# A change to a kernel

A Trainium2 kernel in raw Bass. Each change is traced through the code before it is run; then its result is given, and at the end why.

## The inputs

From the reference program:

~~~python
kernel_name = 'mk_macaron_d2_jaxref_r8_4f1001'
~~~

The reference program's inputs, by name, type and shape:

~~~text
L0_attn_hidden_states: float32 [4, 1024, 256]
L0_attn_Wq: float32 [2048, 256]
L0_attn_bq: float32 [2048]
L0_attn_Wk: float32 [512, 256]
L0_attn_bk: float32 [512]
L0_attn_Wv: float32 [512, 256]
L0_attn_bv: float32 [512]
L0_attn_Wo: float32 [256, 2048]
L0_ffn_weight: float32 [256, 256]
L0_ffn_bias: float32 [256]
L1_attn_w_qkv: float32 [256, 6144]
L1_attn_w_out: float32 [2048, 256]
L1_ffn_Wr: float32 [256, 1]
L1_ffn_br: float32 [1]
L1_ffn_W1: float32 [256, 1024]
L1_ffn_b1: float32 [1024]
L1_ffn_W2: float32 [1024, 256]
L1_ffn_b2: float32 [256]
~~~

## The kernel

This version passes the check below. Parts that the changes do not touch are left out, as marked.

~~~python
import concourse.bass as bass
from concourse import mybir
from contextlib import ExitStack
F32 = mybir.dt.float32
F32R = mybir.dt.float32r
BF16 = mybir.dt.bfloat16
ALU = mybir.AluOpType
ACT = mybir.ActivationFunctionType
AX = mybir.AxisListType
P = 128
B, S, D = 4, 1024, 256
KT = D // P
TB = S // P
NT = B * TB
H, HD = 16, 128
KVH = 4
GQ = H // KVH
CH = 512
# ... lines 19 to 23 left out
MAGIC = 1.5 * 2.0 ** 23
# ... lines 25 to 33 left out
class Shared:
    def __init__(self, nc, ctx):
        def sb(name, shape, dt):
            return ctx.enter_context(nc.sbuf_tensor(name, shape, dt))
# ... lines 38 to 52 left out
    def sem(self, name):
        self.sems.append(self.nc.alloc_semaphore(name=name))
        return self.sems[-1]
# ... lines 56 to 59 left out
def setup_phase(nc, sh, x_in, w_in, bias_in):
    with ExitStack() as ctx:
        def sb(name, shape, dt):
            return ctx.enter_context(nc.sbuf_tensor(name, shape, dt))
# ... lines 64 to 68 left out
        wq = sb("qw_int", [P, KT, D], BF16)
# ... lines 70 to 82 left out
        def _(pool):
            nc.gpsimd.memset(sh.ident[:], 0.0).then_inc(s_id, 1)
            pool.wait_ge(s_id, 1)
            nc.gpsimd.affine_select(out=sh.ident[:], in_=sh.ident[:], compare_op=ALU.not_equal, fill=1.0,
                                    base=0, pattern=[[-1, P]], channel_multiplier=1).then_inc(s_id, 1)
# ... lines 88 to 122 left out
def aggregate(nc, dve, sh, s_mv, g, n=TB, lo=0):
# ... lines 124 to 139 left out
def quant_ffn_phase(nc, sh, tag, batches):
    G = TB
    with ExitStack() as ctx:
        def sb(name, shape, dt):
            return ctx.enter_context(nc.sbuf_tensor(f"{tag}_{name}", shape, dt))
# ... lines 145 to 195 left out
        def _(pool):
# ... lines 197 to 205 left out
            def add(g):
# ... lines 207 to 221 left out
        def _(act):
            def convert(g, first):
# ... lines 224 to 227 left out
                for j in range(G + 1):
                    if j < G:
                        nc.scalar.activation(qm[:, j, :], xn[:, j, :], ACT.Copy, scale=rec[:, j:j + 1],
                                             bias=MAGIC).then_inc(s_qm, 1)
# ... lines 232 to 268 left out
def ln_rstd(nc, pool, sh, ln, g, n=TB, lo=0):
# ... lines 270 to 275 left out
PAIR = 2 * D
# ... lines 277 to 289 left out
class Plan:
    def __init__(self, begin, end, rows, chain, tail):
        self.rows = rows
        self.at, self.first, self.last = {}, {}, {}
        t = begin
        for kind, b, earliest in chain:
# ... lines 296 to 303 left out
        for kind, b in tail:
# ... lines 305 to 324 left out
    def job(self, t):
        if t not in self.at:
            return None
        kind, b, s = self.at[t]
        if s not in STEPS[kind][0]:
            return None
        name, part = STEPS[kind][0][s]
        return name, self.no[kind, b], part
# ... lines 333 to 335 left out
        if kind in HIGHS:
# ... lines 337 to 339 left out
        self.taker.append((kind in ACT_TAKES, counts[key]))
    def made(self, kind, v, part):
        return self.place[kind, v, part] + 1
class Chain:
    def __init__(self, nc, sh, sb):
        def region(name, width):
            base = nc.sbuf_base
            plain = sb(name, [P, width], F32)
# ... lines 348 to 362 left out
        self.before = sb("before", [P, P], F32)
# ... lines 364 to 375 left out
        self.zero, self.one = self.cols[:, 0:1], self.cols[:, 1:2]
        self.tiles = r1[:].rearrange("p (t d) -> p t d", t=TB)
        self.xs = r1[:, 0:2 * PAIR].rearrange("p (a d) -> p a d", a=2)
# ... lines 379 to 389 left out
    def begin(self, sh, tag, plan, ps_job, tile):
        def sem(name):
            return sh.sem(f"{tag}_{name}")
        self.plan, self.ps_job, self.tile = plan, ps_job, tile
        self.ln = Ln(sh, tag)
        self.made, self.high, self.taken, self.took = (sem(n) for n in ("made", "high", "taken", "took"))
        self.xs_set, self.w_hi, self.w_lo = sem("xs"), sem("w_hi"), sem("w_lo")
        self.q_xn, self.q_amax, self.q_sc, self.q_rec, self.q_qm, self.q_qb, self.q_bias, self.q_add = (
            sem(f"q_{n}") for n in ("xn", "amax", "scale", "rec", "qm", "qb", "bias", "add"))
        self.f_xn, self.f_dot, self.f_l, self.f_half, self.f_add, self.f_nm, self.f_e, self.f_cmp = (
            sem(f"f_{n}") for n in ("xn", "dot", "l", "half", "add", "nm", "e", "cmp"))
        self.f_part, self.f_rank, self.f_hot, self.f_sel, self.f_es, self.f_zs, self.f_zi, self.f_wt = (
            sem(f"f_{n}") for n in ("part", "rank", "hot", "sel", "es", "zs", "zi", "wt"))
        self.f_g, self.f_gh, self.f_gl, self.f_oh = (sem(f"f_{n}") for n in ("g", "gh", "gl", "oh"))
        self.f_ol = sem("f_ol")
# ... lines 405 to 427 left out
        kind, b, s = c.plan.at[t]
        for part, steps in ((W1, W1_STEPS), (W2, W2_STEPS)):
# ... lines 430 to 438 left out
def split_mlp(nc, pool, c, part, v, src):
    hi, lo = weight_unit(c, part, v)
    f, m = v // 8, v % 8 // 2
    if part == W1:
        pool.wait_ge(c.made, c.plan.made("G", f, 0) if m < 2 else c.plan.made("M1", f, m - 2))
    else:
        pool.wait_ge(c.made, c.plan.made("HX", f, 1) if m == 0 else c.plan.made("M2", f, m - 1))
    n = mlp_split(part, v)
    nc.gpsimd.tensor_tensor(hi, src, c.zero.to_broadcast([P, D]), ALU.add).then_inc(c.w_hi, 1)
    pool.wait_ge(c.w_hi, n)
    nc.gpsimd.tensor_tensor(lo, src, hi.bitcast(F32), ALU.subtract).then_inc(c.w_lo, 1)
    pool.wait_ge(c.w_lo, n)
def pool_constants(nc, pool, c, s_const):
# ... lines 452 to 454 left out
    nc.gpsimd.iota(c.r2[:, 0:P].bitcast(mybir.dt.int32), pattern=[[1, P]], base=0, channel_multiplier=0).then_inc(s_const, 1)
# ... lines 456 to 461 left out
def pool_background(nc, pool, sh, c, t):
    if t not in c.plan.at:
        return
    kind, b, s = c.plan.at[t]
# ... lines 466 to 468 left out
    if kind in QUANT:
        if s == 6:
            pool.wait_ge(c.q_xn, TB * (n + 1))
            at = c.group(b, 0, TB)
            nc.gpsimd.tensor_tensor(at, at, sh.bias_half[:].unsqueeze(1).to_broadcast([P, TB, D]), ALU.add).then_inc(c.q_bias, 1)
        if 14 <= s < 18:
# ... lines 475 to 478 left out
            nc.gpsimd.tensor_tensor(at, at, c.half, ALU.add).then_inc(c.q_add, 1)
    if kind in ROUTED and s in HALVES:
# ... lines 481 to 483 left out
        nc.gpsimd.tensor_tensor(at, c.half, at, ALU.add).then_inc(c.f_add, 1)
def act_evict(nc, act, c, t):
    if not c.plan.job(t - 1):
        return
    kind, v, part = c.plan.job(t - 1)
    if kind in ("QP", "M2", "SC"):
        return
    act.wait_ge(c.made, c.plan.made(kind, v, part))
# ... lines 492 to 498 left out
    elif kind == "R":
        nc.scalar.activation(c.row[:, part * CH:(part + 1) * CH], src[:], ACT.Copy).then_inc(c.took, 1)
# ... lines 501 to 508 left out
    else:
        if part:
            act.wait_ge(c.f_gl, 2 * v + 1)
        for j in range(4):
            last = nc.scalar.activation(c.g[:, j, :], src[:, j * P:(j + 1) * P], ACT.Gelu,
                                        bias=c.b1[:, 4 * part + j:4 * part + j + 1])
# ... lines 515 to 518 left out
def act_background(nc, act, c, t):
    if t not in c.plan.at:
        return
    kind, b, s = c.plan.at[t]
    n = c.plan.no[kind, b]
    if kind in QUANT:
        if s in (8, 10):
            if s == 8:
                act.wait_ge(c.q_rec, n + 1)
            for j in range(s // 2 * 4 - 16, s // 2 * 4 - 12):
                nc.scalar.activation(c.tiles[:, j, :], c.tiles[:, j, :], ACT.Copy, scale=c.rec[:, j:j + 1],
                                     bias=MAGIC).then_inc(c.q_qm, 1)
        if s in (9, 11):
            lo = 4 * (s == 11)
            act.wait_ge(c.q_qm, TB * n + lo + 4)
            nc.scalar.activation(c.qb[:, lo:lo + 4, :], c.tiles[:, lo:lo + 4, :], ACT.Copy, bias=-MAGIC).then_inc(c.q_qb, 1)
    if kind in ROUTED:
# ... lines 536 to 541 left out
        if s == 14:
            act.wait_ge(c.f_nm, n + 1)
            nc.scalar.activation(c.ex[:], c.logit[:], ACT.Exp, bias=c.peak[:, 0:1]).then_inc(c.f_e, 1)
# ... lines 545 to 547 left out
def dve_evict(nc, dve, sh, c, t):
    if not c.plan.job(t - 1):
        return
    kind, v, part = c.plan.job(t - 1)
    b = c.plan.at[t - 1][1]
    if kind in ACT_TAKES:
        return
    src = c.bank(kind, v, part)
    if kind in ("X", "G"):
        dve.wait_ge(c.high, c.plan.high[kind, v, part])
    else:
        dve.wait_ge(c.made, c.plan.made(kind, v, part))
# ... lines 560 to 566 left out
    elif kind == "X":
        at_ = (slice(None), v % 2, slice(None), slice(PAIR // 2 * part, PAIR // 2 * (part + 1)))
        nc.vector.tensor_tensor(c.xl[at_], src[:].rearrange("p (k t) -> p k t", k=KT), c.xh[at_].bitcast(F32),
                                ALU.subtract).then_inc(c.taken, 1)
    elif kind == "G":
        nc.vector.tensor_reduce(c.zsum[:, 0:1], src[:, D:D + TB], AX.X, ALU.add).then_inc(c.f_zs, 1)
        nc.vector.tensor_tensor(c.fl, src[:, 0:D].rearrange("p (k t) -> p k t", k=KT), c.fh.bitcast(F32),
                                ALU.subtract).then_inc(c.taken, 1)
# ... lines 575 to 578 left out
    elif kind == "M2":
        if part:
            dve.wait_ge(c.taken, c.plan.by_dve["M2", v, part - 1])
        nc.vector.tensor_tensor(c.o[:], src[:, 0:D], c.o[:] if part else c.b2[:], ALU.add).then_inc(c.taken, 1)
# ... lines 583 to 618 left out
def dve_background(nc, dve, sh, c, t):
    if t not in c.plan.at:
        return
    kind, b, s = c.plan.at[t]
# ... lines 623 to 627 left out
    if kind == "X" and 4 <= s < 8:
        part = s - 4
        if part >= 2:
            dve.wait_ge(c.made, c.plan.made("X", n, part - 2))
        for j in range(2):
            layernorm_tile(nc, sh, c.xs[:, part % 2, j * D:(j + 1) * D], c.x(b, 2 * part + j), 2 * part + j).then_inc(c.xs_set, 1)
    if kind in QUANT:
# ... lines 635 to 647 left out
    if kind in ROUTED:
# ... lines 649 to 656 left out
        if s == 9:
            dve.wait_ge(c.f_dot, TB * n + TB)
            nc.vector.tensor_scalar(c.logit[:], c.logit[:], c.br[:, 0:1], None, ALU.add).then_inc(c.f_l, 1)
# ... lines 660 to 665 left out
        if s == 26:
            dve.wait_ge(c.f_cmp, 23 * n + 23)
            nc.vector.tensor_tensor(c.part_rank[:], c.higher[:, 0], c.higher[:, 1], ALU.add).then_inc(c.f_part, 1)
            dve.wait_ge(c.f_part, n + 1)
            nc.vector.tensor_tensor(c.rank[:], c.part_rank[:], c.higher[:, 2], ALU.add).then_inc(c.f_rank, 1)
# ... lines 671 to 679 left out
        if s in (38, 40):
            i = (s - 38) // 2
            dve.wait_ge(c.f_gh, 2 * n + i + 1)
            nc.vector.tensor_tensor(c.gl[:, 4 * i:4 * i + 4, :], c.g, c.gh[:, 4 * i:4 * i + 4, :].bitcast(F32),
                                    ALU.subtract).then_inc(c.f_gl, 1)
        if s == 49:
            dve.wait_ge(c.f_oh, n + 1)
            nc.vector.tensor_tensor(c.ofl, c.o[:], c.ofh.bitcast(F32), ALU.subtract).then_inc(c.f_ol, 1)
def pe_background(nc, pe, sh, c, t):
    if not c.plan.job(t):
        return
    kind, v, part = c.plan.job(t)
# ... lines 692 to 751 left out
    last.then_inc(c.made, 1)
# ... lines 753 to 756 left out
PK = 2 * HD
KROW = 2 * PK + 2
N_STEPS = {6: 0, 8: 1, 10: 2, 12: 3}
def linear_rows():
    rows = {}
# ... lines 762 to 772 left out
        for s, part in N_STEPS.items():
            rows.setdefault(LOOP * (b - 1) + s, []).append(("N", b, part))
    return rows
def linear_attention_phase(nc, sh, c, a):
    rows = linear_rows()
# ... lines 778 to 780 left out
    made, high, by_dve = plan.made, plan.high, plan.by_dve
    kv_time = {}
    for t in range(BEGIN, END):
        for kind, v, part in rows.get(t, []):
            if kind == "KV":
                kv_time[t] = len(kv_time), v, part
    made_time = {}
    for t in range(BEGIN, END + LAG):
        for kind, v, part in rows.get(t, []):
            if kind == "MADE":
                made_time[t] = 2 * v + part
    with ExitStack() as ctx:
        def sb(name, shape, dt):
            return ctx.enter_context(nc.sbuf_tensor(f"li_{name}", shape, dt))
        def pair(name, shape):
            return sb(f"{name}_hi", shape, F32R), sb(f"{name}_lo", shape, F32R)
        def sem(name):
            return sh.sem(f"li_{name}")
        KV = KVH * HD
        xh, xl, w_raw = c.xh, c.xl, c.tiles.rearrange("p t d -> p (t d)")
        xs = sb("xn", [P, PAIR], F32)
        wh, wl = pair("wkv", [P, KT, 2 * KV])
        bkv = sb("bkv", [P, 2 * KV], F32)
        z = sb("z", [P, 3, 2 * PK], F32)
        ekk = sb("ekk", [P, 2, PK], F32)
        f = sb("f", [P, 2, CH], F32)
        ph, pl = pair("phi", [P, LAG + 1, CH])
        kvh, kvl = pair("kv", [P, TB, KROW])
# ... lines 809 to 819 stand in the diff
        raw = sb("raw", [P, 2, D], F32)
        ps_q = [ctx.enter_context(nc.psum_tensor(f"li_ps_q{i}", [P, CH], F32)) for i in range(2)]
        ps_y = ctx.enter_context(nc.psum_tensor("li_ps_y", [P, TC, CH], F32))
        ps_job = [ctx.enter_context(nc.psum_tensor(f"li_ps_job{i}", [P, CH], F32)) for i in range(2)]
        c.begin(sh, "lc", plan, ps_job, lambda b: TB * b)
# ... lines 825 to 834 stand in the diff
        s_split = sem("split")
        block = ctx.enter_context(nc.Block())
        def q_step(t):
            return 0 <= t < END
        def y_step(t):
            return LAG <= t < END + LAG
        def x_tile_of(m, j):
# ... lines 842 to 847 left out
        def old_sums(eng, v):
            if v:
                eng.wait_ge(c.made, made("SUM", 2 * v - 1, 0))
        @block.sync
        def _(sp):
            sp.dma_start(bkv[:], a["lin_kv_b"].partition_broadcast(P)).then_inc(s_w, 16)
            sp.dma_start(w_raw, a["lin_kv_w"]).then_inc(s_w, 16)
            sp.dma_start(c.wr[:], a["router_w"].partition_broadcast(P)).then_inc(s_small, 16)
            sp.dma_start(c.br[:], a["router_b"].partition_broadcast(P)).then_inc(s_small, 16)
            sp.dma_start(c.b1[:], a["mlp_b1"]).then_inc(s_small, 16)
# ... lines 858 to 880 stand in the diff
                    sp.dma_start(raw[:, n % 2, :], mlp_source(a, part, v)).then_inc(s_raw[n % 2], 16)
                    n += 1
        @block.gpsimd
        def _(pool):
            pool_constants(nc, pool, c, s_const)
            n = 0
            def split_wq(hh):
                par = hh % 2
# ... lines 889 to 906 stand in the diff
                    pool.wait_ge(s_ph, k + 1)
                    nc.gpsimd.tensor_tensor(pl[:, k % (LAG + 1), :], f[:, k % 2, :], ph[:, k % (LAG + 1), :].bitcast(F32),
                                            ALU.subtract).then_inc(s_pl, 1)
                if y_step(t - 1):
                    m = t - 1 - LAG
                    pool.wait_ge(s_y3, m + 1)
                    x = x_tile_of(m, 3)
                    nc.gpsimd.tensor_tensor(x, ybuf[:, m % 2, :], x, ALU.add).then_inc(s_x3, 1)
# ... lines 915 to 925 stand in the diff
                for part, v in mlp_pieces(c, t):
                    pool.wait_ge(s_raw[n % 2], 16 * (n // 2) + 16)
                    split_mlp(nc, pool, c, part, v, raw[:, n % 2, :])
                    nc.gpsimd.sem_inc(s_split, 1)
                    n += 1
                if t - LOOP * (t // LOOP) == 3 and t // LOOP + 1 < B:
                    ln_rstd(nc, pool, sh, ln, t // LOOP + 1, TB, TB)
                pool_background(nc, pool, sh, c, t)
        @block.scalar
        def _(act):
            def evict(t):
                for kind, v, part in rows.get(t - 1, []):
                    if kind == "KV":
                        continue
                    act.wait_ge(c.made, made(kind, v, part))
# ... lines 941 to 944 left out
                    elif kind == "SUM":
                        g = v % KVH
                        nc.scalar.activation(kvs[:, g % 2, :], src[:, (g % 2) * HD:(g % 2 + 1) * HD], ACT.Copy).then_inc(s_kvs, 1)
                        nc.scalar.activation(mh[:, GQ * g:GQ * (g + 1), D:MW], src[:, PK:PK + 2].unsqueeze(1).to_broadcast([P, GQ, 2]),
                                             ACT.Copy).then_inc(c.high, 1)
                    elif kind == "TURN":
                        nc.scalar.activation(kvTh[:, v % 2, :], src[:, 0:HD], ACT.Copy).then_inc(c.high, 1)
                    else:
                        at = GQ * (v % KVH) + 2 * part
# ... lines 954 to 957 left out
            act.wait_ge(s_const, 7)
            for t in range(TB):
                nc.scalar.activation(kvh[:, t, 2 * PK:KROW], c.one.to_broadcast([P, 2]), ACT.Copy).then_inc(s_ones, 1)
                nc.scalar.activation(kvl[:, t, 2 * PK:KROW], c.zero.to_broadcast([P, 2]), ACT.Copy).then_inc(s_ones, 1)
            act.wait_ge(s_small, 64)
            for t in range(BEGIN, plan.end):
                evict(t)
# ... lines 965 to 975 stand in the diff
                    act.wait_ge(s_y, t - LAG + 1)
                    nc.scalar.activation(norm[:], ps_y[:, :, D], ACT.Copy, bias=ATT_EPS).then_inc(s_norm, 1)
                if t - 1 in kv_time:
                    k, v, i = kv_time[t - 1]
                    act.wait_ge(c.taken, by_dve["KV", v, i])
                    nc.scalar.activation(ekk[:, k % 2, :], z[:, k % 3, 0:PK], ACT.Relu, scale=-1.0).then_inc(s_ek, 1)
                    act.wait_ge(s_ek, 2 * k + 1)
                    nc.scalar.activation(ekk[:, k % 2, :], ekk[:, k % 2, :], ACT.Exp, scale=-1.0).then_inc(s_ek, 1)
                if t - 2 in kv_time:
                    k, v, i = kv_time[t - 2]
                    act.wait_ge(s_phik, k + 1)
                    if i == 0:
                        old_sums(act, v)
                    nc.scalar.activation(kvh[:, i, 0:2 * PK], z[:, k % 3, :], ACT.Copy).then_inc(s_kvh, 1)
                if q_step(t):
                    act.wait_ge(s_f, t + 1)
                    nc.scalar.activation(ph[:, t % (LAG + 1), :], f[:, t % 2, :], ACT.Copy).then_inc(s_ph, 1)
                if y_step(t):
                    m = t - LAG
                    act.wait_ge(s_rn, m + 1)
# ... lines 996 to 1005 stand in the diff
        @block.vector
        def _(dve):
            def evict(t):
                for kind, v, part in rows.get(t - 1, []):
                    src = c.bank(kind, v, part)
                    if kind == "KV":
                        k = kv_time[t - 1][0]
# ... lines 1013 to 1019 stand in the diff
                    dve.wait_ge(c.high, high[kind, v, part])
                    if kind == "N":
                        at = (slice(None), v % 2, slice(None), slice(2 * P * part, 2 * P * (part + 1)))
                        nc.vector.tensor_tensor(xl[at], src[:].rearrange("p (k t) -> p k t", k=KT), xh[at].bitcast(F32),
                                                ALU.subtract).then_inc(c.taken, 1)
                    elif kind == "SUM":
                        at = (slice(None), slice(GQ * (v % KVH), GQ * (v % KVH + 1)), slice(D, MW))
                        nc.vector.tensor_tensor(ml[at], src[:, PK:PK + 2].unsqueeze(1).to_broadcast([P, GQ, 2]),
                                                mh[at].bitcast(F32), ALU.subtract).then_inc(c.taken, 1)
                    elif kind == "TURN":
                        nc.vector.tensor_tensor(kvTl[:, v % 2, :], src[:, 0:HD], kvTh[:, v % 2, :].bitcast(F32),
                                                ALU.subtract).then_inc(c.taken, 1)
                    else:
                        at = (slice(None), slice(GQ * (v % KVH) + 2 * part, GQ * (v % KVH) + 2 * part + 2), slice(0, D))
                        nc.vector.tensor_tensor(ml[at], src[:].rearrange("p (a d) -> p a d", a=2), mh[at].bitcast(F32),
                                                ALU.subtract).then_inc(c.taken, 1)
            def normalise(t):
                b, s = t // LOOP + 1, t % LOOP
                if b >= B:
# ... lines 1039 to 1047 left out
                if s + 1 in N_STEPS:
# ... lines 1049 to 1051 left out
                    if part:
                        dve.wait_ge(c.made, made("N", b, part - 1))
                    elif b:
                        dve.wait_ge(c.made, made("N", b - 1, 3))
                    for j in range(2):
                        layernorm_tile(nc, sh, xs[:, j * D:(j + 1) * D], sh.x[:, b * TB + 2 * part + j, :],
                                       TB + 2 * part + j).then_inc(s_xs, 1)
            dve.wait_ge(s_wh, 1)
            nc.vector.tensor_tensor(wl[:].rearrange("p a b -> p (a b)"), w_raw, wh[:].rearrange("p a b -> p (a b)").bitcast(F32), ALU.subtract).then_inc(s_wl, 1)
            dve.wait_ge(s_small, 64)
            dve.wait_ge(s_const, 7)
            for t in range(BEGIN, plan.end):
                evict(t)
                dve_evict(nc, dve, sh, c, t)
                if t - 2 in kv_time:
                    k = kv_time[t - 2][0]
                    dve.wait_ge(s_ek, 2 * k + 2)
                    zk = z[:, k % 3, 0:PK]
# ... lines 1070 to 1076 stand in the diff
                    dve.wait_ge(s_norm, m + 1)
                    if m:
                        dve.wait_ge(s_y3, m)
                    nc.vector.reciprocal(rnorm[:], norm[:]).then_inc(s_rn, 1)
                    dve.wait_ge(s_rn, m + 1)
# ... lines 1082 to 1092 stand in the diff
        def _(pe):
            def job(kind, v, part):
                out = claim(pe, c, kind, v, part)
                if kind == "N":
                    pe.wait_ge(s_xs, TB * v + 2 * part + 2)
                    for j in range(2):
                        for k in range(KT):
                            last = nc.tensor.transpose(out[:, k * 2 * P + j * P:k * 2 * P + (j + 1) * P],
                                                       xs[:, j * D + k * P:j * D + (k + 1) * P], sh.ident[:])
                elif kind == "KV":
                    b, p = divmod(v, 2)
                    if p == 0 and part == 0:
                        pe.wait_ge(c.taken, by_dve["N", b, 3])
                    ts, ws = slice(part * P, (part + 1) * P), slice(p * 2 * PK, (p + 1) * 2 * PK)
                    for k in range(KT):
                        last = split3(nc, out[:], xh[:, b % 2, k, ts], xl[:, b % 2, k, ts], wh[:, k, ws], wl[:, k, ws],
# ... lines 1109 to 1115 stand in the diff
                                      start=(t == 0), stop=(t == TB - 1))
                elif kind == "TURN":
                    pe.wait_ge(s_kvs, v + 1)
# ... lines 1119 to 1125 stand in the diff
            pe.wait_ge(s_wl, 1)
# ... lines 1127 to 1134 stand in the diff
                    for k in range(KT):
                        ws = slice(k * HD, (k + 1) * HD)
# ... lines 1137 to 1145 stand in the diff
                    pe.wait_ge(s_pl, m + 1)
                    if m % 4 == 0:
                        pe.wait_ge(c.taken, by_dve["MADE", m // LOOP * KVH + head // GQ, head // 2 % 2])
                    for j in range(TC):
                        if m and j < 3:
                            pe.wait_ge(s_x, 3 * (m - 1) + j + 1)
                        elif m:
                            pe.wait_ge(s_y3, m)
                        ts = slice(j * P, (j + 1) * P)
# ... lines 1155 to 1160 stand in the diff
XS = 3
def head_jobs(u):
    own, nxt, last = 0 <= u < UNITS, u + 1 < UNITS, u >= 1
    if u < 0:
        return [(0, "K", 0, 0, False), (1, "K", 0, 1, False), (4, "V", 0, 0, False), (5, "Q", 0, 0, False),
                (6, "V", 0, 1, False), (7, "Q", 0, 1, False)]
    rows = []
    if nxt:
        rows += [(0, "K", u + 1, 0, False), (1, "K", u + 1, 1, False)]
    if u % 2 == 0 and own and u:
        rows += [(1, "V", u // 2, 1, True)]
    if last:
        rows += [(2, "Y", u - 1, 0, False), (3, "Y", u - 1, 1, False)]
    if u % 2 == 0 and own:
        rows += [(4, "V", u // 2, 2, False)]
    if nxt:
        rows += [(5, "Q", u + 1, 0, False)]
    if u % 2 == 0 and own:
        rows += [(5, "V", u // 2, 3, True)]
    if last:
        rows += [(6, "Y", u - 1, 2, False)]
    if u % 2 and nxt:
        rows += [(6, "V", (u + 1) // 2, 0, True)]
    if last:
        rows += [(7, "Y", u - 1, 3, False)]
    if nxt:
        rows += [(7, "Q", u + 1, 1, False)]
    return rows
def attention_rows(heads, t):
    rows = []
# ... lines 1191 to 1195 left out
def attention_phase(nc, sh, c, a, out):
# ... lines 1197 to 1201 left out
    made, high, by_dve, by_act = plan.made, plan.high, plan.by_dve, plan.by_act
    w_in = a["attn_w"]
    with ExitStack() as ctx:
        def sb(name, shape, dt):
            return ctx.enter_context(nc.sbuf_tensor(f"at_{name}", shape, dt))
        def pair(name, shape):
            return sb(f"{name}_hi", shape, F32R), sb(f"{name}_lo", shape, F32R)
        def sem(name):
            return sh.sem(f"at_{name}")
# ... lines 1211 to 1215 left out
        kh, kl = pair("k", [P, 2, S])
        vh, vl = pair("v", [P, TB, 3, HD])
# ... lines 1218 to 1227 left out
        s_spill, s_back = sem("spill"), sem("back")
        s_raw = [sem(f"raw{i}") for i in range(RING)]
        s_wh, s_split = [sem(f"wh{i}") for i in range(4)], sem("split")
        s_w = [sem(f"w{i}") for i in range(4)]
        s_score, s_max, s_exp, s_rinv = (sem(n) for n in ("score", "max", "exp", "rinv"))
        s_pT, s_ph, s_pl = (sem(n) for n in ("pT", "ph", "pl"))
        s_o, s_oh, s_ol = (sem(n) for n in ("o", "oh", "ol"))
        s_out = sem("out")
# ... lines 1236 to 1238 left out
        def ready(dve, kind, b):
            if kind == "QB" and b == 3:
                dve.wait_ge(s_back, 16)
            if kind == "FB":
                dve.wait_ge(c.taken, by_dve["Y", b * H + H - 1, 3])
# ... lines 1244 to 1268 left out
        def _(sp):
            ov = out.rearrange("(t p) d -> p t d", p=P)
            def store(b, lo, hi):
                sp.dma_start(ov[:, b * TB + lo:b * TB + hi, :], c.group(b, lo, hi)).then_inc(s_out, 16)
            sp.dma_start(ov[:, 3 * TB:4 * TB, :], sh.x[:, XS * TB:, :]).then_inc(s_spill, 16)
            n = 0
            for t in range(plan.begin, plan.end):
                for part, v in pieces(t):
                    if n >= RING:
                        sp.wait_ge(s_split, n - RING + 1)
                    sp.dma_start(raw[:, n % RING, :], piece_source(part, v)).then_inc(s_raw[n % RING], 16)
                    n += 1
                for b in range(B - 1):
                    if t == plan.last["FB", b]:
                        sp.wait_ge(c.taken, by_dve["SC", plan.no["FB", b], 3])
                        store(b, 0, TB)
                if t == plan.last["FB", 0] + 1:
                    sp.wait_ge(s_spill, 16)
                    sp.wait_ge(s_out, 16)
                    sp.dma_start(c.group(3, 0, TB), ov[:, 3 * TB:4 * TB, :]).then_inc(s_back, 16)
            for j in range(TB // 2):
                sp.wait_ge(c.taken, by_dve["SC", plan.no["FB", 3], j])
                store(3, 2 * j, 2 * j + 2)
            sp.wait_ge(s_out, 16 * (B - 1 + TB // 2))
        @block.gpsimd
        def _(pool):
# ... lines 1295 to 1297 left out
            def split(part, v):
# ... lines 1299 to 1304 left out
                if part == WV:
                    hi, lo = (w[:, :, (v % 2) * HD:(v % 2 + 1) * HD] for w in (wvh, wvl))
                    src, none = src.rearrange("p (k d) -> p k d", k=KT), nil3
                    if v >= 2:
                        pool.wait_ge(c.made, made("V", v // 2 - 1, 3))
                else:
                    at = min(part, 2)
                    hi, lo = wh[:, at, :], wl[:, at, :]
                    if v >= 1:
                        kind, last = {WK: ("K", 1), WQ: ("Q", 1), WO: ("Y", 3)}[part]
                        pool.wait_ge(c.made, made(kind, v - 1, last))
                nc.gpsimd.tensor_tensor(hi, src, none, ALU.add).then_inc(s_wh[part], 1)
                pool.wait_ge(s_wh[part], v + 1)
                nc.gpsimd.tensor_tensor(lo, src, hi.bitcast(F32), ALU.subtract).then_inc(s_w[part], 1)
# ... lines 1319 to 1326 left out
        def _(act):
# ... lines 1328 to 1331 left out
            def job_high(u, slot, late=False):
                for at, kind, v, part, behind in heads[u]:
                    if kind == "Y" or behind != late or slot not in (None, at + late):
                        continue
                    act.wait_ge(c.made, made(kind, v, part))
                    src = c.bank(kind, v, part)[:]
                    if kind == "K":
                        nc.scalar.activation(kh[:, v % 2, part * CH:(part + 1) * CH], src, ACT.Copy).then_inc(c.high, 1)
                    elif kind == "Q":
                        nc.scalar.activation(qh[:, part * CH:(part + 1) * CH], src, ACT.Copy, scale=SC).then_inc(c.high, 1)
# ... lines 1342 to 1375 left out
        def _(dve):
            def probT_low(u, i, half):
                dve.wait_ge(s_ph, 2 * TB * u + 2 * i + half + 1)
                at = (slice(None), i // TC, slice(4 * half, 4 * half + 4), slice((i % TC) * P, (i % TC + 1) * P))
                nc.vector.tensor_tensor(pl[at], ps_t[:], ph[at].bitcast(F32), ALU.subtract).then_inc(s_pl, 1)
            def job_low(u, slot, late=False):
                for at, kind, v, part, behind in heads[u]:
# ... lines 1383 to 1385 left out
                    if kind == "Y":
                        dve.wait_ge(c.made, made(kind, v, part))
# ... lines 1388 to 1395 left out
                    if kind == "K":
                        at_ = (slice(None), v % 2, slice(part * CH, (part + 1) * CH))
                        nc.vector.tensor_tensor(kl[at_], src, kh[at_].bitcast(F32), ALU.subtract).then_inc(c.taken, 1)
                    elif kind == "Q":
                        at_ = (slice(None), slice(part * CH, (part + 1) * CH))
                        nc.vector.scalar_tensor_tensor(ql[at_], src, SC, qh[at_].bitcast(F32), ALU.mult,
                                                       ALU.subtract).then_inc(c.taken, 1)
                    else:
                        nc.vector.tensor_tensor(head_pair(vl, v, part), src.rearrange("p (t a d) -> p t a d", t=2, a=2),
                                                head_pair(vh, v, part).bitcast(F32), ALU.subtract).then_inc(c.taken, 1)
            def out_low(u, half):
                dve.wait_ge(s_oh, 2 * u + half + 1)
                nc.vector.tensor_tensor(ol[:], ps_o[:], oh[:].bitcast(F32), ALU.subtract).then_inc(s_ol, 1)
# ... lines 1409 to 1444 left out
        def _(pe):
            def job(u, slot):
                for at, kind, v, part, _ in heads[u]:
                    if slot not in (None, at):
                        continue
                    out = claim(pe, c, kind, v, part)[:]
                    if kind in ("K", "Q"):
                        wpart, xpar = {"K": WK, "Q": WQ}[kind], v // H % 2
                        if part == 0:
                            pe.wait_ge(s_w[wpart], v + 1)
                        if kind == "K" and part == 0 and v % H == 0 and v:
                            pe.wait_ge(c.taken, by_dve["X", v // H, 3])
                        for k in range(KT):
                            last = split3(nc, out, wh[:, wpart, k * HD:(k + 1) * HD], wl[:, wpart, k * HD:(k + 1) * HD],
                                          xh[:, xpar, k, part * CH:(part + 1) * CH], xl[:, xpar, k, part * CH:(part + 1) * CH],
                                          start=(k == 0), stop=(k == KT - 1))
                    elif kind == "V":
                        xpar = 2 * v // H % 2
                        if part == 0:
                            pe.wait_ge(s_w[WV], 2 * v + 2)
                        for j in range(2):
                            ts = slice((2 * part + j) * P, (2 * part + j + 1) * P)
                            for k in range(KT):
                                last = split3(nc, out[:, j * 2 * HD:(j + 1) * 2 * HD], xh[:, xpar, k, ts], xl[:, xpar, k, ts],
                                              wvh[:, k, :], wvl[:, k, :], start=(k == 0), stop=(k == KT - 1))
                    else:
                        if part % 2 == 0:
                            pe.wait_ge(s_ol, 2 * v + part // 2 + 1)
                        if part == 0:
                            pe.wait_ge(s_w[WO], v + 1)
                        for j in range(2):
                            at_ = slice((2 * (part % 2) + j) * P, (2 * (part % 2) + j + 1) * P)
                            last = split3(nc, out[:, j * D:(j + 1) * D], oh[:, at_], ol[:, at_],
                                          wh[:, 2, :], wl[:, 2, :], start=True, stop=True)
                    last.then_inc(c.made, 1)
# ... lines 1480 to 1515 left out
            for t in range(plan.begin, plan.end):
# ... lines 1517 to 1539 left out
                job(u, slot)
                pe_background(nc, pe, sh, c, t)
def build(nc, a, out):
    with ExitStack() as ctx:
        sh = Shared(nc, ctx)
        setup_phase(nc, sh, a["x"], a["ffn_w"], a["ffn_b"])
        quant_ffn_phase(nc, sh, "qa", 2)
        c = Chain(nc, sh, lambda name, shape, dt: ctx.enter_context(nc.sbuf_tensor(f"ch_{name}", shape, dt)))
# ... lines 1548 to 1550 left out
def kernel(**inputs):
    import numpy as np
    import concourse.bacc as bacc
    from concourse.bass_utils import run_bass_kernel_spmd as run
    def tr(name):
        return np.asarray(inputs[name])
    pairs = [(name, slice(p * 2 * HD, (p + 1) * 2 * HD)) for p in range(2) for name in "kv"]
    kv_w = np.concatenate([tr(f"L0_attn_W{name}")[at] for name, at in pairs])
    arrays = {
        "x": tr("L0_attn_hidden_states").reshape(B * S, D),
        "ffn_w": tr("L0_ffn_weight"),
# ... lines 1562 to 1570 stand in the diff
        "mlp_w1": tr("L1_ffn_W1").reshape(KT, P, DFF).transpose(1, 0, 2).reshape(P, KT * DFF),
        "mlp_b1": tr("L1_ffn_b1").reshape(FT, P).T,
        "mlp_w2": tr("L1_ffn_W2").reshape(FT, P, D).transpose(1, 0, 2).reshape(P, FT * D),
        "mlp_b2": tr("L1_ffn_b2"),
        "attn_w": np.concatenate([
            tr("L1_attn_w_qkv").reshape(KT, P, 3, H, HD)[:, :, [1, 0, 2]].transpose(3, 1, 2, 0, 4)
            .reshape(H, P, 3 * KT * HD),
            tr("L1_attn_w_out").reshape(H, P, D)], axis=2),
    }
    arrays = {k: np.ascontiguousarray(v) for k, v in arrays.items()}
    nc = bacc.Bacc("TRN2", target_bir_lowering=False, num_devices=1, dynamic_dma_scratch_size=1024)
    aps = {k: nc.dram_tensor(k, v.shape, mybir.dt.from_np(v.dtype), kind="ExternalInput").ap()
           for k, v in arrays.items()}
    out = nc.dram_tensor("out", (B * S, D), F32, kind="ExternalOutput").ap()
    build(nc, aps, out)
    r = run(nc, [arrays], core_ids=[0])
    return r.results[0]["out"].reshape(B, S, D)
~~~

## The check

Each version is built for the chip and then run in the instruction-level simulator with its race detector on. The run must end, and the outputs must be finite and agree with the reference within bounds. A version can fail by a data race, a semaphore race, a deadlock, NaN or inf, wrong values, a read of memory that it has not written, or a refusal by the build. The simulator fills memory that was never written with NaN and refuses most reads of bytes that still belong to an earlier tile.

## Change 1, to the kernel above

~~~diff
--- before.py
+++ after.py
@@ -809,11 +809,20 @@
         kvs = sb("kvs", [P, 2, HD], F32)
         kvTh, kvTl = pair("kvT", [P, 2, HD])
         mh, ml = pair("m", [P, H, MW])
+        def landing(name, shape):
+            base = nc.sbuf_base
+            plain = sb(name, shape, F32)
+            return plain, nc.alloc_sbuf_tensor_at(f"li_{name}_rounded", shape, F32R, offset=base)
         wo_raw = sb("wo_raw", [P, CH], F32)
-        woh, wol = pair("wo", [P, CH])
-        wq_raw = sb("wq_raw", [P, 2, KT * HD + 1], F32)
-        wqh, wql = pair("wq", [P, 2, KT * HD])
-        bias = sb("bias", [P, 2, 2], F32)
+        woh_in, woh = landing("wo_hi", [P, CH])
+        wol_in, wol = landing("wo_lo", [P, CH])
+        wq_raw = sb("wq_raw", [P, 2, KT * HD], F32)
+        wqh_in, wqh = landing("wq_hi", [P, 2, KT * HD])
+        wql_in, wql = landing("wq_lo", [P, 2, KT * HD])
+        wq_kept = nc.dram_tensor("li_wq_kept", (H, 2, P, KT * HD), F32).ap()
+        wo_kept = nc.dram_tensor("li_wo_kept", (2 * KVH, 2, P, CH), F32).ap()
+        bias_in = sb("bias_in", [P, H], F32)
+        bias = sb("bias", [P, 2, H], F32)
         norm = sb("norm", [P, TC], F32)
         rnorm = sb("rnorm", [P, TC], F32)
         ybuf = sb("ybuf", [P, 2, D], F32)
@@ -825,10 +834,12 @@
         c.first_x = 0
         ln = Ln(sh, "li")
         s_const, s_small, s_w, s_wh, s_wl, s_ones = (sem(n) for n in ("const", "small", "w", "wh", "wl", "ones"))
-        s_xs, s_ek, s_phik, s_kvh, s_kl, s_vl, s_kvs = (sem(n) for n in ("xs", "ek", "phik", "kvh", "kl", "vl", "kvs"))
+        s_xs, s_ek, s_phik, s_kvh, s_kl, s_kvs = (sem(n) for n in ("xs", "ek", "phik", "kvh", "kl", "kvs"))
         s_wo, s_woh, s_wol = (sem(n) for n in ("wo", "woh", "wol"))
         s_wq = [sem("wq0"), sem("wq1")]
-        s_wqh, s_wql, s_bias = (sem(n) for n in ("wqh", "wql", "bias"))
+        s_wqh, s_wql, s_bias_in, s_bias = (sem(n) for n in ("wqh", "wql", "bias_in", "bias"))
+        s_wq_kept, s_wq_back = ([sem(f"{n}{i}") for i in range(2)] for n in ("wq_kept", "wq_back"))
+        s_wo_kept, s_wo_back = sem("wo_kept"), sem("wo_back")
         s_q, s_uq, s_eq, s_f, s_ph, s_pl, s_y, s_norm, s_rn, s_x, s_y3, s_x3 = (sem(n) for n in (
             "q", "uq", "eq", "f", "ph", "pl", "y", "norm", "rn", "x", "y3", "x3"))
         s_raw = [sem("raw0"), sem("raw1")]
@@ -858,23 +869,55 @@
             sp.dma_start(c.b2[:], a["mlp_b2"].partition_broadcast(P)).then_inc(s_small, 16)
             def load_wq(hh):
                 if hh >= 2:
-                    sp.wait_ge(s_bias, 2 * (hh - 1))
-                sp.dma_start(wq_raw[:, hh % 2, :], a["lin_q_w"][hh % H, :, :]).then_inc(s_wq[hh % 2], 16)
+                    sp.wait_ge(s_wql, hh - 1)
+                sp.dma_start(wq_raw[:, hh % 2, :], a["lin_q_w"][hh, :, :]).then_inc(s_wq[hh % 2], 16)
+            def keep_wq(hh):
+                sp.wait_ge(s_wql, hh + 1)
+                sp.dma_start(wq_kept[hh, 0], wqh[:, hh % 2, :].bitcast(F32)).then_inc(s_wq_kept[hh % 2], 16)
+                sp.dma_start(wq_kept[hh, 1], wql[:, hh % 2, :].bitcast(F32)).then_inc(s_wq_kept[hh % 2], 16)
+            def fetch_wq(hh):
+                if hh == H:
+                    sp.wait_ge(s_wq_kept[0], 32 * (H // 2))
+                    sp.wait_ge(s_wq_kept[1], 32 * (H // 2))
+                sp.wait_ge(s_q, 2 * hh - 2)
+                sp.dma_start(wqh_in[:, hh % 2, :], wq_kept[hh % H, 0]).then_inc(s_wq_back[hh % 2], 16)
+                sp.dma_start(wql_in[:, hh % 2, :], wq_kept[hh % H, 1]).then_inc(s_wq_back[hh % 2], 16)
             def load_wo(i):
                 if i >= 1:
                     sp.wait_ge(s_wol, i)
                 g, j = i // 2 % KVH, i % 2
                 sp.dma_start(wo_raw[:], a["lin_out_w"][g, :, j * CH:(j + 1) * CH]).then_inc(s_wo, 16)
+            def keep_wo(i):
+                sp.wait_ge(s_wol, i + 1)
+                sp.dma_start(wo_kept[i, 0], woh[:].bitcast(F32)).then_inc(s_wo_kept, 16)
+                sp.dma_start(wo_kept[i, 1], wol[:].bitcast(F32)).then_inc(s_wo_kept, 16)
+            def fetch_wo(i):
+                if i == 2 * KVH:
+                    sp.wait_ge(s_wo_kept, 32 * 2 * KVH)
+                sp.wait_ge(c.made, made("MADE", (i - 1) // 2, (i - 1) % 2))
+                sp.dma_start(woh_in[:], wo_kept[i % (2 * KVH), 0]).then_inc(s_wo_back, 16)
+                sp.dma_start(wol_in[:], wo_kept[i % (2 * KVH), 1]).then_inc(s_wo_back, 16)
             load_wq(0)
+            sp.dma_start(bias_in[:], a["lin_q_b"]).then_inc(s_bias_in, 16)
             load_wq(1)
             load_wo(0)
-            wo, n = 1, 0
+            n = 0
             for t in range(BEGIN, plan.end):
-                if t % 2 == 0 and t >= 0 and t // 2 + 2 < B * H:
-                    load_wq(t // 2 + 2)
-                if t - 1 in made_time and wo < 2 * KVH * B:
-                    load_wo(wo)
-                    wo += 1
+                if t % 2 == 0 and 0 <= t < 2 * H:
+                    keep_wq(t // 2)
+                for hh in ((t // 2 + 2,) if t >= 0 and t % 2 == 0 else ()) + ((H,) if t == 2 * H - 2 else ()):
+                    if hh < H:
+                        load_wq(hh)
+                    elif t != 2 * H - 4 and hh < B * H:
+                        fetch_wq(hh)
+                if t - 1 in made_time:
+                    i = made_time[t - 1]
+                    if i < 2 * KVH:
+                        keep_wo(i)
+                    if i + 1 < 2 * KVH:
+                        load_wo(i + 1)
+                    elif i + 1 < 2 * KVH * B:
+                        fetch_wo(i + 1)
                 for part, v in mlp_pieces(c, t):
                     if n >= 2:
                         sp.wait_ge(s_split, n - 1)
@@ -889,18 +932,16 @@
                 pool.wait_ge(s_wq[par], 16 * (hh // 2) + 16)
                 if hh >= 2:
                     pool.wait_ge(s_q, 2 * hh - 2)
-                nc.gpsimd.tensor_tensor(wqh[:, par, :], wq_raw[:, par, 0:KT * HD], c.zero.to_broadcast([P, KT * HD]),
+                    pool.wait_ge(s_wq_kept[par], 32 * (hh // 2))
+                nc.gpsimd.tensor_tensor(wqh[:, par, :], wq_raw[:, par, :], c.zero.to_broadcast([P, KT * HD]),
                                         ALU.add).then_inc(s_wqh, 1)
                 pool.wait_ge(s_wqh, hh + 1)
-                nc.gpsimd.tensor_tensor(wql[:, par, :], wq_raw[:, par, 0:KT * HD], wqh[:, par, :].bitcast(F32),
+                nc.gpsimd.tensor_tensor(wql[:, par, :], wq_raw[:, par, :], wqh[:, par, :].bitcast(F32),
                                         ALU.subtract).then_inc(s_wql, 1)
-            def take_bias(hh):
-                par = hh % 2
-                if hh >= 2:
-                    pool.wait_ge(s_f, 2 * hh - 2)
-                b = wq_raw[:, par, KT * HD:]
-                nc.gpsimd.tensor_tensor(bias[:, par, 0:1], c.zero, b, ALU.subtract).then_inc(s_bias, 1)
-                nc.gpsimd.tensor_tensor(bias[:, par, 1:2], b, c.one, ALU.add).then_inc(s_bias, 1)
+            pool.wait_ge(s_bias_in, 16)
+            nc.gpsimd.tensor_tensor(bias[:, 0, :], c.zero.to_broadcast([P, H]), bias_in[:], ALU.subtract).then_inc(s_bias, 1)
+            nc.gpsimd.tensor_tensor(bias[:, 1, :], bias_in[:], c.one.to_broadcast([P, H]), ALU.add).then_inc(s_bias, 1)
+            split_wq(0)
             for t in range(BEGIN, plan.end):
                 if q_step(t - 1):
                     k = t - 1
@@ -915,11 +956,11 @@
                 if t - 3 in kv_time:
                     k, v, i = kv_time[t - 3]
                     pool.wait_ge(s_kvh, k + 1)
-                    nc.gpsimd.tensor_tensor(kvl[:, i, 0:PK], z[:, k % 3, 0:PK], kvh[:, i, 0:PK].bitcast(F32),
+                    nc.gpsimd.tensor_tensor(kvl[:, i, 0:2 * PK], z[:, k % 3, :], kvh[:, i, 0:2 * PK].bitcast(F32),
                                             ALU.subtract).then_inc(s_kl, 1)
-                if -2 <= t and t // 2 + 1 < B * H:
-                    (take_bias if t % 2 else split_wq)(t // 2 + 1)
-                if t + 1 in made_time:
+                if t % 2 == 0 and 0 <= t < 2 * H - 2:
+                    split_wq(t // 2 + 1)
+                if made_time.get(t + 1, 2 * KVH) < 2 * KVH:
                     i = made_time[t + 1]
                     pool.wait_ge(s_woh, i + 1)
                     nc.gpsimd.tensor_tensor(wol[:], wo_raw[:], woh[:].bitcast(F32), ALU.subtract).then_inc(s_wol, 1)
@@ -965,11 +1006,11 @@
                 act_evict(nc, act, c, t)
                 if q_step(t):
                     act.wait_ge(s_q, t + 1)
-                    act.wait_ge(s_bias, 2 * (t // 2 + 1))
+                    act.wait_ge(s_bias, 2)
                     if t >= 2:
                         act.wait_ge(s_pl, t - 1)
                     nc.scalar.activation(f[:, t % 2, :], ps_q[t % 2][:], ACT.Relu, scale=-1.0,
-                                         bias=bias[:, t // 2 % 2, 0:1]).then_inc(s_uq, 1)
+                                         bias=bias[:, 0, t // 2 % H:t // 2 % H + 1]).then_inc(s_uq, 1)
                     act.wait_ge(s_uq, t + 1)
                     nc.scalar.activation(f[:, t % 2, :], f[:, t % 2, :], ACT.Exp, scale=-1.0).then_inc(s_eq, 1)
                 if y_step(t):
@@ -996,10 +1037,11 @@
                     if m >= 2:
                         act.wait_ge(s_x3, m - 1)
                     nc.scalar.activation(ybuf[:, m % 2, :], ps_y[:, 3, 0:D], ACT.Copy, scale=rnorm[:, 3:4]).then_inc(s_y3, 1)
-                if t + 1 in made_time:
+                if made_time.get(t + 1, 2 * KVH) < 2 * KVH:
                     i = made_time[t + 1]
                     act.wait_ge(s_wo, 16 * i + 16)
                     if i:
+                        act.wait_ge(s_wo_kept, 32 * i)
                         act.wait_ge(c.made, made("MADE", (i - 1) // 2, (i - 1) % 2))
                     nc.scalar.activation(woh[:], wo_raw[:], ACT.Copy).then_inc(s_woh, 1)
                 act_background(nc, act, c, t)
@@ -1013,7 +1055,6 @@
                         dve.wait_ge(c.made, made(kind, v, part))
                         if k >= 3:
                             dve.wait_ge(s_kl, k - 2)
-                            dve.wait_ge(s_vl, k - 2)
                         at = v % 2 * 2 * PK
                         nc.vector.tensor_tensor(z[:, k % 3, :], src[:], bkv[:, at:at + 2 * PK], ALU.add).then_inc(c.taken, 1)
                         continue
@@ -1070,7 +1111,7 @@
                     nc.vector.scalar_tensor_tensor(zk, zk, 1.0, ekk[:, k % 2, :], ALU.add, ALU.max).then_inc(s_phik, 1)
                 if q_step(t):
                     dve.wait_ge(s_eq, t + 1)
-                    nc.vector.scalar_tensor_tensor(f[:, t % 2, :], ps_q[t % 2][:], bias[:, t // 2 % 2, 1:2], f[:, t % 2, :],
+                    nc.vector.scalar_tensor_tensor(f[:, t % 2, :], ps_q[t % 2][:], bias[:, 1, t // 2 % H:t // 2 % H + 1], f[:, t % 2, :],
                                                    ALU.add, ALU.max).then_inc(s_f, 1)
                 if y_step(t):
                     m = t - LAG
@@ -1082,11 +1123,6 @@
                     for j in range(3):
                         x = x_tile_of(m, j)
                         nc.vector.scalar_tensor_tensor(x, ps_y[:, j, 0:D], rnorm[:, j:j + 1], x, ALU.mult, ALU.add).then_inc(s_x, 1)
-                if t - 3 in kv_time:
-                    k, v, i = kv_time[t - 3]
-                    dve.wait_ge(s_kvh, k + 1)
-                    nc.vector.tensor_tensor(kvl[:, i, PK:2 * PK], z[:, k % 3, PK:], kvh[:, i, PK:2 * PK].bitcast(F32),
-                                            ALU.subtract).then_inc(s_vl, 1)
                 normalise(t)
                 dve_background(nc, dve, sh, c, t)
         @block.tensor
@@ -1109,7 +1145,6 @@
                                       start=(k == 0), stop=(k == KT - 1))
                 elif kind == "SUM":
                     pe.wait_ge(s_kl, TB * (v // 2 + 1))
-                    pe.wait_ge(s_vl, TB * (v // 2 + 1))
                     ds = slice((v % 2) * HD, (v % 2 + 1) * HD)
                     for t in range(TB):
                         last = split3(nc, out[:, 0:PK + 2], kvh[:, t, ds], kvl[:, t, ds], kvh[:, t, PK:], kvl[:, t, PK:],
@@ -1119,7 +1154,11 @@
                     last = nc.tensor.transpose(out[:, 0:HD], kvs[:, v % 2, :], sh.ident[:])
                 else:
                     pe.wait_ge(c.taken, by_dve["TURN", v, 0])
-                    pe.wait_ge(s_wol, 2 * v + part + 1)
+                    i = 2 * v + part
+                    if i < 2 * KVH:
+                        pe.wait_ge(s_wol, i + 1)
+                    else:
+                        pe.wait_ge(s_wo_back, 32 * (i - 2 * KVH + 1))
                     last = split3(nc, out[:], kvTh[:, v % 2, :], kvTl[:, v % 2, :], woh[:], wol[:], start=True, stop=True)
                 last.then_inc(c.made, 1)
             pe.wait_ge(s_ones, 2 * TB)
@@ -1127,8 +1166,10 @@
             pe.wait_ge(s_const, 7)
             for t in range(BEGIN, plan.end):
                 if q_step(t):
-                    if t % 2 == 0:
+                    if t % 2 == 0 and t // 2 < H:
                         pe.wait_ge(s_wql, t // 2 + 1)
+                    elif t % 2 == 0:
+                        pe.wait_ge(s_wq_back[t // 2 % 2], 32 * (t // 2 // 2 - H // 2 + 1))
                     if t >= 2:
                         pe.wait_ge(s_f, t - 1)
                     ts = slice((t % 2) * CH, (t % 2 + 1) * CH)
@@ -1137,9 +1178,6 @@
                         last = split3(nc, ps_q[t % 2][:], wqh[:, t // 2 % 2, ws], wql[:, t // 2 % 2, ws],
                                       xh[:, t // LOOP % 2, k, ts], xl[:, t // LOOP % 2, k, ts], start=(k == 0), stop=(k == KT - 1))
                     last.then_inc(s_q, 1)
-                for kind, v, part in rows.get(t, []):
-                    job(kind, v, part)
-                pe_background(nc, pe, sh, c, t)
                 if y_step(t):
                     m = t - LAG
                     head = m // 2 % H
@@ -1155,6 +1193,9 @@
                         last = split3(nc, ps_y[:, j, 0:MW], ph[:, m % (LAG + 1), ts], pl[:, m % (LAG + 1), ts],
                                       mh[:, head, :], ml[:, head, :], start=True, stop=True)
                     last.then_inc(s_y, 1)
+                for kind, v, part in rows.get(t, []):
+                    job(kind, v, part)
+                pe_background(nc, pe, sh, c, t)
 UNITS = B * H
 RING = 4
 SLOTS = TB * UNITS
@@ -1562,9 +1603,8 @@
         "ffn_b": tr("L0_ffn_bias"),
         "lin_kv_w": kv_w.reshape(2 * KVH * HD, KT, P).transpose(2, 1, 0).reshape(P, KT * 2 * KVH * HD),
         "lin_kv_b": np.concatenate([tr(f"L0_attn_b{name}")[at] for name, at in pairs]),
-        "lin_q_w": np.concatenate([
-            tr("L0_attn_Wq").reshape(H, HD, KT, P).transpose(0, 3, 2, 1).reshape(H, P, KT * HD),
-            tr("L0_attn_bq").reshape(H, HD, 1)], axis=2),
+        "lin_q_w": tr("L0_attn_Wq").reshape(H, HD, KT, P).transpose(0, 3, 2, 1).reshape(H, P, KT * HD),
+        "lin_q_b": tr("L0_attn_bq").reshape(H, HD).T,
         "lin_out_w": tr("L0_attn_Wo").reshape(D, KVH, GQ, HD).transpose(1, 3, 2, 0).reshape(KVH, HD, GQ * D),
         "router_w": tr("L1_ffn_Wr").reshape(D),
         "router_b": tr("L1_ffn_br"),
~~~

### Trace

1. Hunks in order.
 - Allocations: `landing` makes an F32 tensor and an F32R alias at the same offset for woh, wol, wqh, wql. `wq_raw` loses its bias column. DRAM `wq_kept`, `wo_kept` are added. `bias` becomes [P,2,H], with `bias_in`.
 - Semaphores: `s_vl` goes; `s_bias_in`, `s_wq_kept[2]`, `s_wq_back[2]`, `s_wo_kept`, `s_wo_back` come.
 - sync: heads 0..15 are loaded, split and kept; later heads are fetched already split. The same goes for wo pieces 0..7.
 - gpsimd: bias is formed once; `split_wq` runs for 16 heads; the kvl subtraction covers both halves.
 - scalar, vector: bias slices, woh only for i<8, the DVE kvl half removed.
 - tensor: new weight waits; the y step moves before the row jobs.
 - host: `lin_q_w` and `lin_q_b` are separate.

2. Landing aliases. `base = nc.sbuf_base` is read before `sb` allocates, so the alias starts where the plain tensor does, provided no padding is inserted. `Chain.region` prints the same `base = nc.sbuf_base` followed by `plain = sb(...)`; its alias line is left out. All preceding shapes are whole multiples of 4 bytes. [P,2,H] is 128 bytes, `wq_raw` 2048 bytes, against the old 2056. If the base needed rounding, the offset asked for the alias would differ from the plain tensor's start, but each preceding size in this phase is a multiple of 32: `wo_raw` 2048, `kvTh` 1024; `mh`'s width MW is not printed as a number. It is D+2 = 258 by `D:MW` taking 2 columns, so 16·258·4 = 16512 = 516·32. `kvh` is 8·514·4 = 16448 = 514·32. Offsets stay aligned.

3. Space. wq_raw shrinks 16 bytes, bias goes from 16 to 128 bytes, bias_in adds 64. Net growth is about 160 bytes per partition. The landing pairs replace pairs of equal size, if the alias call does not itself reserve. The total cannot be formed from the printed lines.

4. Bias. `lin_q_b` on the host is [HD,H] = [128,16], made contiguous. `bias_in` is [P,16], loaded once; Pool waits `s_bias_in` 16 and writes `bias[:,0,:]` = 0 − b and `bias[:,1,:]` = b + 1. `c.zero` and `c.one` come from `pool_constants`, run just before on the same engine. Are they complete? The Trainium skill's GPSIMD page says consecutive Pool instructions do not synchronise across cores; but the old `split_wq` at t = −2 read `c.zero` likewise, in a version that passes. Any wait inside `pool_constants` is left out. ACT and DVE both pass `s_const` 7 before their loops. ACT waits `s_bias` 2. DVE reads `bias[:,1]` after `s_eq`, which follows ACT's wait. Index `t // 2 % H` for t = 0..127 gives 0..15. Sound.

5. Q weights, first trips. Pool: `split_wq(0)` before the loop, then at t = 0, 2, ..., 28, `split_wq(1..15)`. PE at t = 2 waits `s_wql` 2. For hh = 2, t = 2: Pool waits `s_wq[0]` ≥ 32, `s_q` ≥ 2, `s_wq_kept[0]` ≥ 32. SP at t = 0: `keep_wq(0)` waits `s_wql` 1, issues two DMAs on `s_wq_kept[0]` (to 32), then `load_wq(2)` waits `s_wql` ≥ 1, already met. Pool's wait at 32·(2//2) = 32 is the full sum of keep 0, and keep 2 cannot be issued before split 2. For hh = 15: 32·7 = 224, meaning keeps 1,3,..,13, seven of them. Right.

6. A read of wq_raw slot 0 by split 0 ends before `s_wql` 1, so `load_wq(2)` is safe. `s_wq` carries one DMA at a time per parity: load 2 is issued after split 0, which waited for load 0. The two keep DMAs share a semaphore, but only full sums are waited for.

7. Tail of the kept set. `keep_wq` runs at even t from 0 to 30, for 0..15. Loads: `t//2+2` < 16 means t ≤ 26. At t = 28, hh = 16 is skipped by `t != 2*H - 4`. At t = 30: tuple is (17, 16), in that order. Is hh = 17 fetched before hh = 16, and does its guard exist? `fetch_wq(17)` is called first, when `hh == H` is false, so it waits only `s_q` ≥ 32. It then writes `wqh_in[:, 1]` from `wq_kept[1]`.

8. Check that order. The expression is `((t // 2 + 2,) if t >= 0 and t % 2 == 0 else ()) + ((H,) if t == 2 * H - 2 else ())`; at t = 30 it yields 17 then 16. `s_q` ≥ 2·17 − 2 = 32 means q steps 0..31 are done, so head 15 has finished reading slot 1. Next, does this block? `s_q` reaches 32 only after PE's steps 30 and 31, which need head 15 (`s_wql` 16, Pool at t = 28): available. Steps 30 and 31 do not depend on head 16. SP stalls at its t = 30 until PE's step 31. What do PE steps up to 31 need from SP's later entries? MLP pieces, raw loads and wo loads at SP's t = 30 or 31 come after this point.

9. Does PE's t = 30 or 31 wait on such a load before issuing q step 31? Within PE's t = 30: q step 30, y step, row jobs, `pe_background`. A MADE job at t = 30 or 31 waits `s_wol`/`s_wo_back`, loaded by SP at one past the preceding job's t. If MADE jobs stood at 29 and 30, SP's load at t = 30 would be stuck behind `s_q` 32, while PE's job at 30 waits for it: a cycle. The made rows lie in lines left out. However, the batch period: LOOP rows per batch, `m // LOOP * KVH + head//GQ`, with m = 2·head steps, so LOOP = 32, and t = 30 is batch 0's end. MADE jobs of a batch (8) must be ready every 8 steps of m, which begin with LAG. ACT prepares woh at `t + 1 in made_time` and SP loads at `t − 1`. Whether `mlp_pieces` yields any piece at t = 30, and whether PE consumes it at t ≤ 31, is unprinted.

10. The race in the fetch of hh = 17. Its source `wq_kept[1]` was written by `keep_wq(1)` at t = 2. Does any wait order that write before the read? SP itself waits for no `s_wq_kept[1]` before issuing `fetch_wq(17)`. But Pool's `split_wq(3)` waited `s_wq_kept[1]` ≥ 32, and `s_wql` 4 follows it; SP's `keep_wq(3)` waited `s_wql` ≥ 4. So keep 1 landed, transitively. The chain holds for DRAM. The fetch's destination is `wqh[:,1]`, which `keep_wq(15)` may still be reading: that DMA was issued earlier in the same t = 30 branch? `keep_wq(t//2)` at t = 30 is `keep_wq(15)`, issued just before.

11. Close that. `keep_wq(15)` reads `wqh[:,1,:]` and `wql[:,1,:]`, increments `s_wq_kept[1]` to 256. `fetch_wq(17)` writes those same bytes. The only wait on 256 (`32 * (H // 2)`) sits under `if hh == H`, executed in `fetch_wq(16)` after 17 has been issued. `s_q` ≥ 32 orders PE's reads only. The Trainium skill's DMA page says two DMAs through the same engine are not ordered and asks for a wait on the first one's completion semaphore. Nothing else waits: Pool has no `split_wq(17)`. This looks like an unordered write after read, unless the loop sends 16 first.

12. Re-reading the slot schedule for 16: at t = 28, hh = 16 would need `s_q` ≥ 30 and the kept set; delayed to t = 30, appended second. So indeed 17 precedes 16. The page does say an earlier descriptor has finished reading when a later one completes within one queue of one engine, but that orders completion on one engine only. Keep 15 reads SBUF [128,256] rows and writes DRAM; fetch 17 the reverse. Both split sixteen ways by partitions, so each engine handles the same partitions in ring order, yet write starts against reads are not given as ordered by semaphore, which a race detector follows. In time the keep is issued when `s_wql` 16 is met (about t = 28) and the fetch after q step 31, but that gap is timing, not order.

13. Remaining places. wo: `keep_wo(i)` waits `s_wol`; ACT waits `s_wo_kept` 32·i before rewriting woh, and Pool's wol follows `s_woh`. `fetch_wo(8)` follows `keep_wo(7)` with a wait on 256 in the same call: correct order there. `fetch_wo(9)` waits MADE 8, which waited `s_wo_back` 32. Steady fetch 18: `s_q` ≥ 34, and PE waited `s_wq_back[0]` 32 for head 16; head 18 waits 64. Sound.

14. kvl: the Pool covers both halves, `s_kl` gates z reuse at `k − 2` and SUM at TB·(v//2+1). Previous readers of kvl are held by `old_sums` through `s_kvh`. The PE reorder puts y before MADE jobs at the same t; y at m waits `by_dve["MADE"]`, an earlier eviction, and MADE rows that overwrite mh are evicted later. Lines that place them are left out.

15. Weighing. The certain-looking fault is the unguarded `fetch_wq(17)` against `keep_wq(15)` on slot 1, met on any schedule because no semaphore orders them. A stall at SP t = 30 is only possible, resting on unprinted rows. The forecast is a data race reported on the wqh/wql slot 1 bytes.

Verdict before the run: it fails with a data race (chance of passing: 14 in 100).

### Result

The version read memory that it had not written, or went out of bounds.

~~~text
RuntimeError: Attempt to read data for sbuf tensor li_wo_hi_rounded_392 (id: 81) accessed memory that's potentially conflicting with
  - li_wo_hi (line 794, 
~~~

## Trying a fix

The refused read names `li_wo_hi_rounded`, and the bytes belong to `li_wo_hi`, from line 794; the message is cut there. Aliasing alone is likely not refused: `split_wq(0)` earlier writes and reads its rounded alias. Ownership changes when `fetch_wo(8)` lands through `woh_in`; the MADE job for i = 8 then reads `woh` after only `s_wo_back`. Change 1's `landing` fetches set this off, and `wol`, `wqh`, `wql` share the slip. A repair must write each byte through the F32R name before PE reads it. An F32R DMA destination is a cast, which the Trainium skill's DMA page reserves for GpSimd, so engine copies in place supply it. Separately, step 11 holds: `fetch_wq(17)` overtakes the wait on `keep_wq(15)`; head 16 must go first.

~~~diff
--- before.py
+++ after.py
@@ -906,5 +906,5 @@
                 if t % 2 == 0 and 0 <= t < 2 * H:
                     keep_wq(t // 2)
-                for hh in ((t // 2 + 2,) if t >= 0 and t % 2 == 0 else ()) + ((H,) if t == 2 * H - 2 else ()):
+                for hh in ((H,) if t == 2 * H - 2 else ()) + ((t // 2 + 2,) if t >= 0 and t % 2 == 0 else ()):
                     if hh < H:
                         load_wq(hh)
@@ -939,4 +939,12 @@
                 nc.gpsimd.tensor_tensor(wql[:, par, :], wq_raw[:, par, :], wqh[:, par, :].bitcast(F32),
                                         ALU.subtract).then_inc(s_wql, 1)
+            def round_wq(hh):
+                par = hh % 2
+                pool.wait_ge(s_wq_back[par], 32 * (hh // 2 - H // 2 + 1))
+                nc.gpsimd.tensor_tensor(wqh[:, par, :], wqh_in[:, par, :], c.zero.to_broadcast([P, KT * HD]),
+                                        ALU.add).then_inc(s_wqh, 1)
+                pool.wait_ge(s_wqh, hh + 1)
+                nc.gpsimd.tensor_tensor(wql[:, par, :], wql_in[:, par, :], c.zero.to_broadcast([P, KT * HD]),
+                                        ALU.add).then_inc(s_wql, 1)
             pool.wait_ge(s_bias_in, 16)
             nc.gpsimd.tensor_tensor(bias[:, 0, :], c.zero.to_broadcast([P, H]), bias_in[:], ALU.subtract).then_inc(s_bias, 1)
@@ -959,10 +967,13 @@
                     nc.gpsimd.tensor_tensor(kvl[:, i, 0:2 * PK], z[:, k % 3, :], kvh[:, i, 0:2 * PK].bitcast(F32),
                                             ALU.subtract).then_inc(s_kl, 1)
-                if t % 2 == 0 and 0 <= t < 2 * H - 2:
-                    split_wq(t // 2 + 1)
-                if made_time.get(t + 1, 2 * KVH) < 2 * KVH:
+                if t % 2 == 0 and 0 <= t and t // 2 + 1 < B * H:
+                    (split_wq if t // 2 + 1 < H else round_wq)(t // 2 + 1)
+                if t + 1 in made_time:
                     i = made_time[t + 1]
                     pool.wait_ge(s_woh, i + 1)
-                    nc.gpsimd.tensor_tensor(wol[:], wo_raw[:], woh[:].bitcast(F32), ALU.subtract).then_inc(s_wol, 1)
+                    if i < 2 * KVH:
+                        nc.gpsimd.tensor_tensor(wol[:], wo_raw[:], woh[:].bitcast(F32), ALU.subtract).then_inc(s_wol, 1)
+                    else:
+                        nc.gpsimd.tensor_tensor(wol[:], wol_in[:], c.zero.to_broadcast([P, CH]), ALU.add).then_inc(s_wol, 1)
                 for part, v in mlp_pieces(c, t):
                     pool.wait_ge(s_raw[n % 2], 16 * (n // 2) + 16)
@@ -1038,11 +1049,15 @@
                         act.wait_ge(s_x3, m - 1)
                     nc.scalar.activation(ybuf[:, m % 2, :], ps_y[:, 3, 0:D], ACT.Copy, scale=rnorm[:, 3:4]).then_inc(s_y3, 1)
-                if made_time.get(t + 1, 2 * KVH) < 2 * KVH:
+                if t + 1 in made_time:
                     i = made_time[t + 1]
-                    act.wait_ge(s_wo, 16 * i + 16)
+                    if i < 2 * KVH:
+                        act.wait_ge(s_wo, 16 * i + 16)
+                        if i:
+                            act.wait_ge(s_wo_kept, 32 * i)
+                    else:
+                        act.wait_ge(s_wo_back, 32 * (i - 2 * KVH + 1))
                     if i:
-                        act.wait_ge(s_wo_kept, 32 * i)
                         act.wait_ge(c.made, made("MADE", (i - 1) // 2, (i - 1) % 2))
-                    nc.scalar.activation(woh[:], wo_raw[:], ACT.Copy).then_inc(s_woh, 1)
+                    nc.scalar.activation(woh[:], (wo_raw if i < 2 * KVH else woh_in)[:], ACT.Copy).then_inc(s_woh, 1)
                 act_background(nc, act, c, t)
         @block.vector
@@ -1155,9 +1170,5 @@
                 else:
                     pe.wait_ge(c.taken, by_dve["TURN", v, 0])
-                    i = 2 * v + part
-                    if i < 2 * KVH:
-                        pe.wait_ge(s_wol, i + 1)
-                    else:
-                        pe.wait_ge(s_wo_back, 32 * (i - 2 * KVH + 1))
+                    pe.wait_ge(s_wol, 2 * v + part + 1)
                     last = split3(nc, out[:], kvTh[:, v % 2, :], kvTl[:, v % 2, :], woh[:], wol[:], start=True, stop=True)
                 last.then_inc(c.made, 1)
@@ -1167,8 +1178,6 @@
             for t in range(BEGIN, plan.end):
                 if q_step(t):
-                    if t % 2 == 0 and t // 2 < H:
+                    if t % 2 == 0:
                         pe.wait_ge(s_wql, t // 2 + 1)
-                    elif t % 2 == 0:
-                        pe.wait_ge(s_wq_back[t // 2 % 2], 32 * (t // 2 // 2 - H // 2 + 1))
                     if t >= 2:
                         pe.wait_ge(s_f, t - 1)
~~~

Fetched bytes are read through the landing names, rewritten in place through the F32R names, and only then reach PE; `s_wol` and `s_wql` count every piece and head. Fetching head 16 first puts both `s_wq_kept` waits before the fetch of 17. No space is added. Risks are a cycle at unprinted MADE or MLP rows now that Pool and ACT wait for fetches, and ownership kept coarser than bytes. A pass is more likely than not. Chance of passing: 66 in 100.

The patched version passed the check.

The run confirms that writing each fetched piece through the F32R name before PE reads it ends the refusal; nothing ran on a chip. It gives up the Pool saving: `round_wq` costs two Pool operations per head, as `split_wq` does. The fetched pieces were rounded before they were kept, so the copies only rewrite the same values under the other name: they satisfy the check and mend no fault that a chip would meet. "A repair must" and "so engine copies in place supply it" rule out more than was tested: a fetch into `woh[:].bitcast(F32)` would also write under the F32R name without a cast. "after only `s_wo_back`" is false: the job also waits `c.taken`. "step 11 holds" is too strong: within one ring a later write follows an earlier read. No run tested the reordering alone.

## Why change 1 failed

The rule comes from the check: the simulator refuses most reads of bytes that still belong to another tensor. Before the change every wq and wo split was written and read under one F32R name, with `.bitcast(F32)` only as a view of it.

`fetch_wo(8)` is the first wo access under a plain name. The message prints no instruction, so PE's `split3` as the reader is likely rather than shown.

On a chip, both names are the same bytes and PE waits for both DMAs' full increments, so only the checker objects to this pair. No chip run was made.

The trace in hindsight. Step 2 visited the place and went wrong. It tested only whether the alias "starts where the plain tensor does", and leaned on `Chain.region` having the same opening lines. It never asked under which name the bytes were last written. What protects `Chain.region`'s aliases is in lines left out.

Step 13 called the wo path sound from semaphores alone, missing the change of name between `woh_in[:]` and `woh[:]`.

Steps 11 and 15 forecast a race of `fetch_wq(17)` with `keep_wq(15)`. The failing run reported no such race, but it stopped on the refusal; the patched version fetches head 16 first, so its pass does not test the old order. Within one ring a later packet's write comes after an earlier packet's read. If both DMAs place each partition on the same ring, as step 12 itself assumes, that orders this pair without a semaphore, so step 12 is wrong to conclude that only timing separates them.

Step 3 has the shrink wrong: `wq_raw` shrinks 8 bytes, from 2056 to 2048, so the sum of the sizes grows by 168. Step 9 is wrong that MADE jobs must be ready every 8 steps of m: PE waits for a new one at each `m % 4 == 0`, so every 4.

To carry over. When a change overlays two SBUF tensors at one offset, check for each read that the bytes were last written under the name being read. Correct addresses and semaphores do not satisfy this checker; rewriting the bytes under the reader's name did here.
